# A change to a kernel

A Trainium2 kernel in raw Bass. Each change is traced through the code before it is run; then its result is given, and at the end why.

## The inputs

The reference program's inputs, by name, type and shape:

~~~text
x: float32 [16, 512, 256]
adj: float32 [16, 512, 512]
L0_gnn_Wv: float32 [256, 256]
L0_gnn_bv: float32 [256]
L0_gnn_aw: float32 [512, 1]
L0_gnn_ab: float32 [1]
L0_gnn_Wk: float32 [3, 256, 256]
L0_gnn_bk: float32 [3, 256]
L1_gnn_Wq_w: float32 [256, 256]
L1_gnn_Wq_b: float32 [256]
L1_gnn_Wk_w: float32 [256, 256]
L1_gnn_Wk_b: float32 [256]
L1_gnn_Wv_w: float32 [256, 256]
L1_gnn_Wv_b: float32 [256]
~~~

## The kernel

This version passes the check below. Parts that the changes do not touch are left out, as marked.

~~~python
import concourse.bass as bass
from concourse import mybir
from contextlib import ExitStack
def gnn_two_layer_kernel(nc, x, x_t, adj_t, w0_all, wv0, bv0, aw, ab, bk0, wq_bq, wk, wv_t,
                         bq_row, bk_row, bk_col, bv1, out):
    f32 = mybir.dt.float32
    f32r = mybir.dt.float32r
    ALU = mybir.AluOpType
    ACT = mybir.ActivationFunctionType
    P = 128
    B, N, D = x.shape
    T = N // P
    C = D // P
    E = D + 2
    NEG_SLOPE = 0.2
    EPS = 1e-5
    FIRST_LOOPED, LAST_LOOPED = 2, B - 3
# ... lines 18 to 20 left out
    with ctx:
        def sb(name, shape, dt=f32):
            return ctx.enter_context(nc.sbuf_tensor(name, shape, dt))
        def sem(name, n=None):
            if n is None:
                return ctx.enter_context(nc.semaphore(name))
            return [ctx.enter_context(nc.semaphore(f"{name}_{t}")) for t in range(n)]
# ... lines 28 to 32 left out
        w_hi = sb("w_hi", [P, C, 2 * D + E], f32r)
        w_lo = sb("w_lo", [P, C, 2 * D + E], f32r)
        m_hi = sb("m_hi", [P, C, D], f32r)
        m_lo = sb("m_lo", [P, C, D], f32r)
# ... lines 37 to 40 left out
        g_bias = sb("g_bias", [P, C])
# ... lines 42 to 52 left out
        alpha = sb("alpha", [P, T, N])
        e2 = sb("e2", [P, 2, N])
        alpha_hi = sb("alpha_hi", [P, 2, T, N], f32r)
        alpha_lo = sb("alpha_lo", [P, 2, T, N], f32r)
# ... lines 57 to 64 left out
        x1t_hi = sb("x1t_hi", [P, C, N], f32r)
        x1t_lo = sb("x1t_lo", [P, C, N], f32r)
        g_hi = sb("g_hi", [P, C, N], f32r)
        g_lo = sb("g_lo", [P, C, N], f32r)
# ... lines 69 to 77 left out
        mv1 = sb("mv1", [P, T, 2])
# ... lines 79 to 81 left out
        rstd1 = sb("rstd1", [P, T])
# ... lines 83 to 85 left out
        r2 = shared[:, 1024:2048].rearrange("p (t d) -> p t d", t=T)
        out_sb = shared[:, 2048:3072].rearrange("p (t d) -> p t d", t=T)
        p_full = shared[:, 3072:5120].rearrange("p (t n) -> p t n", t=T)
        w_raw = shared[:, 0:2 * (2 * D + E)].rearrange("p (c n) -> p c n", c=C)
        at = 2 * (2 * D + E)
# ... lines 91 to 109 left out
        ps = [ctx.enter_context(nc.psum_tensor(f"bank{i}", [P, N], f32)) for i in range(8)]
        SCORES = [ps[0], ps[1], ps[2], ps[7]]
# ... lines 112 to 114 left out
        SI = ps[7]
        TY1 = [ps[6], ps[0], ps[1], ps[2]]
        PV = [ps[3], ps[6], ps[4], ps[5]]
        X1T = [ps[0], ps[1]]
        G = [ps[2], ps[3]]
        V = [ps[6], ps[4], ps[5], ps[7]]
        M = [ps[4], ps[5]]
# ... lines 122 to 135 stand in the diff
        w12_done, w0s_done, si_done = sem("w12_done"), sem("w0s_done"), sem("si_done")
        ty2_done, ty1_done, pv_done = sem("ty2_done"), sem("ty1_done"), sem("pv_done")
        scores_done, x1t_done = sem("scores_done"), sem("x1t_done")
        g_done, v_done = sem("g_done"), sem("v_done")
        xw1_ready, y2_hi_ready, y1_hi_ready = sem("xw1_ready"), sem("y2_hi_ready"), sem("y1_hi_ready")
        exps_ready, x1_ready, out_ready = sem("exps_ready"), sem("x1_ready"), sem("out_ready")
        p_exp_ready, p_hi_ready = sem("p_exp_ready"), sem("p_hi_ready")
        x1t_hi_ready, g_hi_ready, v_hi_ready = sem("x1t_hi_ready"), sem("g_hi_ready"), sem("v_hi_ready")
        u0_ready, y2_lo_ready, sj_slope_ready = sem("u0_ready"), sem("y2_lo_ready"), sem("sj_slope_ready")
        sum0_ready, inv0_ready = sem("sum0_ready"), sem("inv0_ready")
        y1_ready, y1_lo_ready = sem("y1_ready"), sem("y1_lo_ready")
        max_ready, alpha_ready = sem("max_ready"), sem("alpha_ready")
        p_ready, p_lo_ready = sem("p_ready"), sem("p_lo_ready")
        h_ready, r_ready, stats0_ready, mv0_ready = sem("h_ready"), sem("r_ready"), sem("stats0_ready"), sem("mv0_ready")
        inv1_ready, r2_ready, stats1_ready, mv1_ready = sem("inv1_ready"), sem("r2_ready"), sem("stats1_ready"), sem("mv1_ready")
        x1t_lo_ready, g_lo_ready, v_lo_ready = sem("x1t_lo_ready"), sem("g_lo_ready"), sem("v_lo_ready")
        gamma_ready = sem("gamma_ready")
        xt_hi_ready, xt_lo_ready = sem("xt_hi_ready"), sem("xt_lo_ready")
        alpha_hi_ready, alpha_lo_ready = sem("alpha_hi_ready"), sem("alpha_lo_ready")
        var0_ready, rstd0_ready = sem("var0_ready"), sem("rstd0_ready")
        var1_ready, rstd1_ready, shift1_ready = sem("var1_ready"), sem("rstd1_ready"), sem("shift1_ready")
        x1_bv_ready = sem("x1_bv_ready")
        passed = sem("passed")
        block = ctx.enter_context(nc.Block())
        class Step:
            def __init__(self, eng, pair, it, values):
                self.eng, self.pair, self.it, self.values = eng, pair, it, values
# ... lines 163 to 166 left out
            def tile(self, k, t):
                n = T * (self.it + k) + t + 1
                if self.pair is None:
                    return n
                return self.value(n, lambda: self.pair * (2 * T) + n)
            def chunk(self, k, c):
                return self.tile(k, (c + 1) * (T // 2) - 1)
            def done(self, k):
                return self.tile(k, T - 1)
            def loads(self, k):
                n = 16 * ((self.it + k) // 2 + 1)
                if self.pair is None:
                    return n
                return self.value(("loads", n), lambda: self.pair * 16 + n)
            def stores(self, k):
                n = 16 * (self.it + k + 1)
                if self.pair is None:
                    return n
                return self.value(("stores", n), lambda: self.pair * 32 + n)
            def live(self, k):
                return self.pair is not None or 0 <= self.it + k < B
            def is_step(self, it):
                return self.pair is None and self.it == it
            def slot(self, k):
                return (self.it + k) % 2
            def graph(self, k):
                return self.it + k if self.pair is None else self.pair * 2 + (self.it + k)
        def steps(eng, step, first):
            for it in range(first, FIRST_LOOPED):
                step(Step(eng, None, it, {}))
            with eng.Fori(1, PAIRS + 1) as pair:
                values = {}
                step(Step(eng, pair, 0, values))
                step(Step(eng, pair, 1, values))
            for it in range(LAST_LOOPED + 1, B + 1):
                step(Step(eng, None, it, {}))
        def wait(eng, semaphore, count):
            if not isinstance(count, int) or count > 0:
                eng.wait_ge(semaphore, count)
        @block.sync
        def _(sp):
# ... lines 208 to 216 left out
            load(w_raw[:, :, 0:D], w0_all[1].rearrange("(p c) n -> p c n", c=C), w12_loaded)
            load(w_raw[:, :, D:2 * D], w0_all[2].rearrange("(p c) n -> p c n", c=C), w12_loaded)
# ... lines 219 to 222 left out
            load(w_raw[:, :, 2 * D:3 * D], w0_all[0].rearrange("(p c) n -> p c n", c=C), w0_loaded)
# ... lines 224 to 236 left out
            def step(at):
                if at.live(0) and at.live(2):
                    wait(sp, xt_lo_ready, at.done(0))
# ... lines 240 to 242 left out
                if at.is_step(B):
                    rows = out[B - 1].rearrange("(p t) d -> p t d", t=T)
                    for half in range(2):
                        some = slice(half * T // 2, (half + 1) * T // 2)
                        wait(sp, out_ready, at.chunk(-1, half))
                        sp.dma_start(rows[:, some, :], out_sb[:, some, :]).then_inc(out_stored, 16)
                elif at.live(-1):
                    wait(sp, out_ready, at.done(-1))
                    sp.dma_start(out[at.graph(-1)].rearrange("(p t) d -> p t d", t=T),
                                 out_sb).then_inc(out_stored, 16)
# ... lines 253 to 256 left out
            sp.wait_ge(out_stored, 16 * (B + 1))
        @block.tensor
        def _(pe):
            def product(dst, terms):
                for n, (stationary, moving) in enumerate(terms):
                    width = moving.shape[-1]
                    last = pe.matmul(dst[:, 0:width], stationary, moving,
                                     start=(n == 0), stop=(n == len(terms) - 1))
                return last
# ... lines 266 to 279 stand in the diff
                        arrive(j)
                    terms = ((a_hi, y_hi), (a_lo, y_hi), (a_hi, y_lo))
                    for n, (a, y) in enumerate(terms):
                        last = pe.matmul(dst[:, 0:y.shape[-1]], a[:, j, nodes(t)], y[:, j, :],
                                         start=(j == 0 and n == 0), stop=(j == T - 1 and n == 2))
                return last
            def ty2(at):
                def alpha_tile(j):
                    wait(pe, alpha_lo_ready, at.tile(1, j))
                wait(pe, y2_lo_ready, at.done(1))
                a_hi, a_lo = alpha_hi[:, at.slot(1), :, :], alpha_lo[:, at.slot(1), :, :]
                for t in range(T):
                    if t == T - 1:
                        if at.live(0):
                            wait(pe, p_exp_ready, at.done(0))
                        else:
                            wait(pe, exps_ready, at.done(1))
                    elif at.is_step(-1) and t == 1:
                        pe.wait_ge(m_copied, 3)
                    aggregate(TY2[t], a_hi, a_lo, y2_hi, y2_lo, t,
                              arrive=alpha_tile if t == 0 else None).then_inc(ty2_done, 1)
            def xw(at, tiles, parts=("w12", "w0s")):
                x_hi, x_lo = (x1t_hi, x1t_lo) if at.is_step(-1) else (xt_hi, xt_lo)
                if 0 in tiles:
                    wait(pe, xt_lo_ready, at.done(2))
                for t in tiles:
# ... lines 306 to 319 stand in the diff
                        if "w0s" in parts:
                            last0s = pe.matmul(to0s[:, 0:E], x_part, w_part[:, c, 2 * D:2 * D + E], start=start, stop=stop)
                    if "w12" in parts:
                        last12.then_inc(w12_done, 1)
                    if "w0s" in parts:
                        last0s.then_inc(w0s_done, 1)
            def si_rows(at):
                wait(pe, u0_ready, at.done(2))
                for t in range(T):
                    column = u0[:, at.slot(2), t, D + 1:D + 2]
                    last = pe.transpose(SI[:, nodes(t)], column.to_broadcast([P, P]), ident[:, :])
                last.then_inc(si_done, T)
            def ty1(at, t):
                def y1_tile(j):
                    wait(pe, y1_lo_ready, at.tile(1, j))
                if t in (0, 2) and at.live(2) and not at.is_step(-1):
                    wait(pe, y2_lo_ready, at.tile(2, t // 2))
                aggregate(ty1_bank(at, t), alpha_hi[:, at.slot(1), :, :], alpha_lo[:, at.slot(1), :, :], y1_hi, y1_lo, t,
                          arrive=y1_tile if t == 0 else None).then_inc(ty1_done, 1)
            def pv(at, t, sources=range(T)):
                def p_tile(j):
                    wait(pe, p_lo_ready, at.tile(0, j))
                if t == 0:
                    if at.live(2):
                        wait(pe, y2_lo_ready, at.tile(2, 2))
                    elif at.live(1):
                        wait(pe, y1_ready, at.tile(1, 0))
                elif t == 1 and at.live(1):
                    wait(pe, h_ready, at.tile(1, 0))
                elif t == 2 and at.live(2):
                    wait(pe, y2_lo_ready, at.done(2))
                last = aggregate(PV[t], p_hi, p_lo, v_hi, v_lo, t, sources, p_tile if t == 0 else None)
# ... lines 352 to 379 stand in the diff
                        wait(pe, exps_ready, at.tile(2, T - 1))
                    product(V[t], [
                        (s[:, c, nodes(t)], m[:, c, :])
                        for c in range(C) for s, m in ((x1t_hi, wv_hi), (x1t_hi, wv_lo), (x1t_lo, wv_hi))
                    ]).then_inc(v_done, 1)
            def step(at):
                if at.is_step(-2):
                    first_step(at)
                    return
                if at.is_step(-1):
# ... lines 390 to 400 left out
                pv(at, 0)
                si_rows(at)
                pv(at, 1)
                x1_transposes(at)
                pv(at, 2)
                pv(at, 3)
# ... lines 407 to 415 stand in the diff
                si_rows(at)
                xw(at, (3,), ("w12",))
            def layer1_weights(at):
                pe.wait_ge(wqk_loaded, 16 * 3)
                pe.wait_ge(y2_lo_ready, T)
                for c in range(C):
                    product(M[c], [(wk_raw[:, o, nodes(c)], wq_raw[:, o, :]) for o in range(C)])
                for c in range(C):
                    last = product(M[0][:, E + c:E + c + 1], [(wq_raw[:, o, nodes(c)], bk_c[:, o:o + 1]) for o in range(C)])
                last.then_inc(m_done, 1)
# ... lines 426 to 437 left out
            def closing_step(at):
                if at.live(0):
                    scores(at)
                if at.live(1):
                    ty2(at)
                    pv(at, 0)
                    for t in range(T):
                        ty1(at, t)
                    pv(at, 1)
                    pv(at, 2)
                    x1_transposes(at)
                    pv(at, 3)
# ... lines 450 to 458 stand in the diff
        def _(act):
            def step(at):
                s0, s1, s2 = at.slot(0), at.slot(1), at.slot(2)
                def exp_p(t):
                    wait(act, scores_done, at.tile(0, t))
                    wait(act, gamma_ready, at.tile(0, t))
                    wait(act, p_lo_ready, at.tile(-1, t))
                    act.activation(p_full[:, t, :], SCORES[t][:, :], ACT.Exp,
                                   bias=gamma[:, t:t + 1]).then_inc(p_exp_ready, 1)
                def hi_p(t):
                    wait(act, p_ready, at.tile(0, t))
                    if t == 0:
                        wait(act, pv_done, at.done(-1))
                    act.activation(p_hi[:, t, :], p_full[:, t, :], ACT.Copy).then_inc(p_hi_ready, 1)
# ... lines 473 to 481 left out
                if at.live(1):
                    for t in range(T):
                        wait(act, y1_ready, at.tile(1, t))
                        if t == 0:
                            wait(act, ty1_done, at.done(0))
                        act.activation(y1_hi[:, t, :], y1[:, t % 2, :], ACT.Copy).then_inc(y1_hi_ready, 1)
                def xw_tile(t):
                    wait(act, w12_done, at.tile(2, t))
                    if t == 0:
                        wait(act, y1_ready, at.done(1))
                    act.activation(xw1[:, t, :], xw_banks(at, t)[0][:, 0:D], ACT.Copy).then_inc(xw1_ready, 1)
                    act.activation(y2_hi[:, t, 0:D], xw_banks(at, t)[0][:, D:2 * D], ACT.Copy).then_inc(y2_hi_ready, 1)
# ... lines 494 to 504 stand in the diff
                            wait(act, shift1_ready, at.chunk(-1, t // 2))
                        norm = act.activation(out_sb[:, t, :], r2[:, t, :], ACT.Identity,
                                              scale=rstd1[:, t:t + 1], bias=shift1[:, t:t + 1])
                        if t % 2 == 1:
# ... lines 509 to 514 stand in the diff
                            wait(act, si_done, at.done(2))
                            wait(act, sj_slope_ready, at.done(2))
                        wait(act, alpha_lo_ready, at.tile(1, t))
                        act.activation(alpha[:, t, :], SI[:, :], ACT.Exp, bias=u0[:, s2, t, D:D + 1])
                        if t < 2:
                            wait(act, max_ready, at.tile(1, t + 2))
                        else:
                            wait(act, max_ready, at.tile(2, t - 2))
                        act.activation(e2[:, t % 2, :], SI[:, :], ACT.Exp, scale=NEG_SLOPE,
                                       bias=sj_slope[:, t:t + 1]).then_inc(exps_ready, 1)
                if at.live(0):
                    exps(0)
                if at.live(1):
                    for c in range(C):
                        wait(act, x1t_done, at.chunk(1, c))
                        if c == 0:
                            wait(act, scores_done, at.done(0))
                        act.activation(x1t_hi[:, c, :], X1T[c][:, :], ACT.Copy).then_inc(x1t_hi_ready, T // C)
# ... lines 533 to 554 stand in the diff
                            wait(act, pv_done, at.done(0))
                        act.activation(v_hi[:, t, 0:D], V[t][:, 0:D], ACT.Copy).then_inc(v_hi_ready, 1)
            act.wait_ge(ones_made, 2)
            steps(act, step, -2)
        @block.vector
        def _(dve):
            def split_lo(dst, src, hi):
                return dve.tensor_tensor(dst, src, plain(hi), ALU.subtract)
            dve.wait_ge(xt_loaded[0], 16)
            dve.tensor_copy(xt_hi[:, :, :], xt[:, 0, :, :]).then_inc(xt_hi_ready, T)
            dve.wait_ge(xt_hi_ready, T)
# ... lines 566 to 574 stand in the diff
            for n, (dst, row, half) in enumerate(wanted):
                dve.scalar_tensor_tensor(dots[:, n, :], row, 1.0, aw_row[:, half * D:(half + 1) * D],
# ... lines 577 to 586 stand in the diff
            dve.tensor_tensor(u0_bias[:, D:D + 1], zc[:, 2:3], ab_col, ALU.add).then_inc(setup_step, 1)
            dve.tensor_tensor(u0_bias[:, 0:D], u0_bias[:, 0:D], bk0_rows[:, 2 * D:3 * D], ALU.add).then_inc(setup_step, 1)
            layer0_steps = len(wanted) + 5
            dve.wait_ge(setup_step, layer0_steps)
            dve.wait_ge(consts_made, 4)
            dve.tensor_copy(y2_hi[:, :, D:E], one_zero[:, :, :]).then_inc(ones_made, 1)
            dve.tensor_copy(v_hi[:, :, D:E], one_zero[:, :, :]).then_inc(ones_made, 1)
# ... lines 594 to 597 left out
            def y2_lo_tile(at, t):
                wait(dve, y2_hi_ready, at.tile(2, t))
                split_lo(y2_lo[:, t, :], xw_banks(at, t)[0][:, D:2 * D], y2_hi[:, t, 0:D]).then_inc(y2_lo_ready, 1)
            def sj_slopes(at):
                wait(dve, u0_ready, at.done(2))
                wait(dve, exps_ready, at.done(1))
                dve.tensor_scalar(sj_slope[:, :], u0[:, at.slot(2), :, D:D + 1].rearrange("p t o -> p (t o)"),
                                  NEG_SLOPE, None, ALU.mult).then_inc(sj_slope_ready, T)
            def xw_steps(at, tiles):
                for t in tiles:
                    u0_tile(at, t)
                    y2_lo_tile(at, t)
                if T - 1 in tiles:
                    sj_slopes(at)
            def step(at):
                s0, s1, s2 = at.slot(0), at.slot(1), at.slot(2)
                def p_mul(t):
                    if at.live(0):
                        wait(dve, p_exp_ready, at.tile(0, t))
                        dve.tensor_tensor(p_full[:, t, :], p_full[:, t, :], adj[:, s0, t, :],
                                          ALU.mult).then_inc(p_ready, 1)
                def p_split(t):
                    if at.live(0):
                        wait(dve, p_hi_ready, at.tile(0, t))
                        split_lo(p_lo[:, t, :], p_full[:, t, :], p_hi[:, t, :]).then_inc(p_lo_ready, 1)
# ... lines 623 to 628 left out
                def y1_full(t):
# ... lines 630 to 633 left out
                    dve.scalar_tensor_tensor(y1[:, t % 2, :], TY2[t][:, 0:D], inv0[:, t:t + 1], xw1[:, t, :],
                                             ALU.mult, ALU.add).then_inc(y1_ready, 1)
                def y1_split(t):
                    wait(dve, y1_hi_ready, at.tile(1, t))
                    split_lo(y1_lo[:, t, :], y1[:, t % 2, :], y1_hi[:, t, :]).then_inc(y1_lo_ready, 1)
# ... lines 639 to 659 left out
                if at.live(1):
                    y1_split(2)
                    y1_split(3)
                if at.is_step(-2):
                    y2_lo_tile(at, 0)
                    y2_lo_tile(at, 1)
# ... lines 666 to 672 stand in the diff
                    if at.live(2):
                        wait(dve, exps_ready, at.tile(2, t))
                        dve.tensor_tensor(alpha[:, t, :], alpha[:, t, :], e2[:, t % 2, :], ALU.max).then_inc(max_ready, 1)
                def a_mul(t):
                    if at.live(2):
                        wait(dve, max_ready, at.tile(2, t))
                        if t == 0:
                            wait(dve, adj_loaded[s2], at.loads(2))
                        dve.tensor_tensor(alpha[:, t, :], alpha[:, t, :], adj[:, s2, t, :],
                                          ALU.mult).then_inc(alpha_ready, 1)
                def h_sum(t):
                    if at.live(1):
# ... lines 685 to 687 left out
                        dve.scalar_tensor_tensor(h[:, t % 2, :], ty1_bank(at, t)[:, 0:D], inv0[:, t:t + 1], u0[:, s1, t, 0:D],
                                                 ALU.mult, ALU.add).then_inc(h_ready, 1)
                def residual0(t):
                    if at.live(1):
                        wait(dve, h_ready, at.tile(1, t))
                        if t == 0:
                            wait(dve, x_loaded[s1], at.loads(1))
                        wait(dve, x1_ready, at.tile(0, t))
# ... lines 696 to 701 left out
                def mean_var0(t):
                    if at.live(1):
                        wait(dve, stats0_ready, at.tile(1, t))
                        wait(dve, x1_ready, at.tile(0, t))
                        dve.sem_inc(passed, 1)
                        dve.bn_aggr(mv0[:, t, :], stats0[:, t, :]).then_inc(mv0_ready, 1)
                def norm0(t):
                    if at.live(1):
                        if t == 0:
                            wait(dve, x1_bv_ready, at.done(0))
                            wait(dve, x1t_done, at.done(0))
                        if t % 2 == 0:
                            wait(dve, rstd0_ready, at.chunk(1, t // 2))
                        dve.tensor_scalar(x1[:, t, :], r[:, t, :], mv0[:, t, 0:1], rstd0[:, t:t + 1],
                                          ALU.subtract, ALU.mult).then_inc(x1_ready, 1)
# ... lines 717 to 720 left out
                def residual1(t):
                    if at.live(0):
                        wait(dve, inv1_ready, at.tile(0, t))
                        wait(dve, x1_bv_ready, at.tile(0, t))
                        wait(dve, out_ready, at.done(-1))
                        dve.scalar_tensor_tensor(r2[:, t, :], PV[t][:, 0:D], inv1[:, t:t + 1], x1_bv[:, t, :],
                                                 ALU.mult, ALU.add).then_inc(r2_ready, 1)
                def stat1(t):
                    if at.live(0):
                        wait(dve, r2_ready, at.tile(0, t))
                        dve.bn_stats(stats1[:, t, :], r2[:, t, :]).then_inc(stats1_ready, 1)
                def mean_var1(t):
                    if at.live(0):
                        wait(dve, stats1_ready, at.tile(0, t))
                        wait(dve, shift1_ready, at.chunk(-1, t // 2))
                        dve.sem_inc(passed, 1)
                        dve.bn_aggr(mv1[:, t, :], stats1[:, t, :]).then_inc(mv1_ready, 1)
# ... lines 738 to 742 left out
                mean_var0(0)
                h_sum(2)
                stat0(1)
                residual0(2)
                mean_var0(1)
                h_sum(3)
                stat0(2)
                residual0(3)
# ... lines 751 to 764 stand in the diff
                if at.live(0):
                    a_max(0)
                inverse1(1)
                residual1(1)
                mean_var1(0)
                if at.live(1):
                    for c in range(C):
                        wait(dve, x1t_hi_ready, at.chunk(1, c))
                        split_lo(x1t_lo[:, c, :], X1T[c][:, :], x1t_hi[:, c, :]).then_inc(x1t_lo_ready, T // C)
# ... lines 774 to 779 stand in the diff
                residual1(2)
                a_mul(0)
                mean_var1(1)
                stat1(2)
                a_max(1)
                inverse1(3)
                a_mul(1)
                residual1(3)
# ... lines 788 to 800 stand in the diff
                        wait(dve, v_hi_ready, at.tile(1, t))
                        dve.tensor_tensor(gamma[:, t:t + 1], V[t][:, D:D + 1], gamma_bias[:, :], ALU.add).then_inc(gamma_ready, 1)
                        split_lo(v_lo[:, t, :], V[t][:, 0:D], v_hi[:, t, 0:D]).then_inc(v_lo_ready, 1)
                        if t == 0:
                            a_mul(3)
                else:
                    a_mul(3)
                if at.is_step(-2):
                    dve.wait_ge(w1_loaded, 16 * 4)
# ... lines 810 to 815 stand in the diff
            def hi(dst, src):
                return pool.tensor_scalar(dst, src, 1.0, 0.0, ALU.mult, ALU.add)
            pool.memset(ident[:, :], 0.0).then_inc(consts_made, 1)
            pool.memset(minus_half[:, :], -0.5).then_inc(consts_made, 1)
            pool.memset(wvt_raw[:, :, D + 1:E], 0.0)
            pool.memset(one_zero[:, :, 0:1], 1.0)
# ... lines 822 to 825 left out
            def inverse_deviation(at, k, pair, mv, mv_ready, var, var_ready, rstd, rstd_ready, read, tile):
                a, b = 2 * pair, 2 * pair + 2
                wait(pool, mv_ready, at.tile(k, b - 1))
                wait(pool, read, at.tile(k - 1, tile))
                pool.sem_inc(passed, 1)
                pool.tensor_scalar(var[:, a:b], mv[:, a:b, 1:2].rearrange("p t o -> p (t o)"), EPS, None,
                                   ALU.add).then_inc(var_ready, T // 2)
                wait(pool, var_ready, at.chunk(k, pair))
                pool.tensor_tensor(rstd[:, a:b], var[:, a:b], minus_half[:, a:b], ALU.pow).then_inc(rstd_ready, T // 2)
            def layer0_scale(at, pair):
# ... lines 836 to 841 stand in the diff
                    last = pool.tensor_scalar(shift1[:, t:t + 1], mv1[:, t, 0:1], rstd1[:, t:t + 1], -1.0,
                                              ALU.mult, ALU.mult)
                last.then_inc(shift1_ready, T // 2)
            def xt_split(at):
                x_hi, x_lo = (x1t_hi, x1t_lo) if at.is_step(-1) else (xt_hi, xt_lo)
                wait(pool, xt_loaded[at.slot(2)], at.loads(2))
                if at.is_step(-1):
                    wait(pool, xt_lo_ready, at.done(1))
                else:
                    wait(pool, w0s_done, at.done(1))
                pool.sem_inc(passed, 1)
# ... lines 853 to 855 left out
                wait(pool, xt_hi_ready, at.done(2))
                for c in range(C):
                    split = pool.tensor_tensor(x_lo[:, c, :], xt[:, at.slot(2), c, :], plain(x_hi[:, c, :]), ALU.subtract)
                split.then_inc(xt_lo_ready, T)
            def weights1_split():
                pool.wait_ge(m_copied, 3)
                pool.wait_ge(w1_loaded, 16 * 4)
                pool.sem_inc(passed, 1)
                hi(wvt_raw[:, :, D:D + 1], m_raw[:, :, D:D + 1]).then_inc(wk_bq_placed, 1)
                hi(m_hi[:, :, :], m_raw[:, :, 0:D])
                pool.wait_ge(wk_bq_placed, 1)
                pool.sem_inc(passed, 1)
                hi(wv_hi[:, :, :], wvt_raw).then_inc(w1_hi_made, 1)
                pool.wait_ge(w1_hi_made, 1)
                pool.tensor_tensor(m_lo[:, :, :], m_raw[:, :, 0:D], plain(m_hi[:, :, :]), ALU.subtract)
                pool.tensor_tensor(wv_lo[:, :, :], wvt_raw, plain(wv_hi[:, :, :]), ALU.subtract).then_inc(w1_split, 1)
            def alpha_split(at, t):
                wait(pool, alpha_ready, at.tile(1, t))
                wait(pool, ty1_done, at.done(-1))
                pool.sem_inc(passed, 1)
                hi(alpha_hi[:, at.slot(1), t, :], alpha[:, t, :]).then_inc(alpha_hi_ready, 1)
                wait(pool, alpha_hi_ready, at.tile(1, t))
                pool.tensor_tensor(alpha_lo[:, at.slot(1), t, :], alpha[:, t, :], plain(alpha_hi[:, at.slot(1), t, :]),
                                   ALU.subtract).then_inc(alpha_lo_ready, 1)
            def step(at):
# ... lines 881 to 888 stand in the diff
                    layer1_scale(at, 0)
                    layer1_scale(at, 1)
                if at.live(0):
                    if at.is_step(0):
                        pool.wait_ge(w1_split, 1)
                    for t in range(T):
                        wait(pool, x1_ready, at.tile(0, t))
# ... lines 896 to 901 left out
def kernel(**inputs):
# ... lines 903 to 908 left out
    B, N, D = x.shape
    x_t = x.reshape(B, 128, N // 128, D).transpose(0, 3, 2, 1).reshape(B, D, N)
    adj_t = adj.reshape(B, 128, N // 128, N).transpose(0, 3, 2, 1).reshape(B, N, N)
# ... lines 912 to 924 left out
    args.append(nc.dram_tensor("out_dram", (B, N, D), _mybir.dt.float32, kind="ExternalOutput").ap())
# ... lines 926 to 928 left out
~~~

## The check

Each version is built for the chip and then run in the instruction-level simulator with its race detector on. The run must end, and the outputs must be finite and agree with the reference within bounds. A version can fail by a data race, a semaphore race, a deadlock, NaN or inf, wrong values, a read of memory that it has not written, or a refusal by the build. The simulator fills memory that was never written with NaN and refuses most reads of bytes that still belong to an earlier tile.

## Change 1, to the kernel above

~~~diff
--- before.py
+++ after.py
@@ -122,14 +122,16 @@
         def ty1_bank(at, t):
             return TY2[t] if at.is_step(-1) else TY1[t]
         def xw_banks(at, t):
-            n = t % 2 if at.is_step(-1) else t
+            n = 0 if at.is_step(-1) and t == 2 else t
             return XW12[n], XW0S[n]
         w12_loaded, w0_loaded, wa_loaded = sem("w12_loaded"), sem("w0_loaded"), sem("wa_loaded")
         wqk_loaded, w1_loaded = sem("wqk_loaded"), sem("w1_loaded")
         adj_loaded, x_loaded, xt_loaded = sem("adj_loaded", 2), sem("x_loaded", 2), sem("xt_loaded", 2)
         out_stored = sem("out_stored")
         consts_made = sem("consts_made")
+        w12_hi_made, w0s_hi_made = sem("w12_hi_made"), sem("w0s_hi_made")
         w12_split, w0s_split = sem("w12_split"), sem("w0s_split")
+        alpha3_hi_made, alpha3_split = sem("alpha3_hi_made"), sem("alpha3_split")
         m_done, m_copied, wk_bq_placed = sem("m_done"), sem("m_copied"), sem("wk_bq_placed")
         w1_hi_made, w1_split, setup_step = sem("w1_hi_made"), sem("w1_split"), sem("setup_step")
         ones_made = sem("ones_made")
@@ -266,14 +268,19 @@
             def nodes(t):
                 return slice(t * P, (t + 1) * P)
             def scores(at):
-                wait(pe, g_lo_ready, at.done(0))
+                wait(pe, g_hi_ready, at.done(0))
                 for t in range(T):
                     if t == T - 1:
                         wait(pe, v_lo_ready, at.done(0))
-                    product(SCORES[t], [
-                        (s[:, c, nodes(t)], m[:, c, :])
-                        for c in range(C) for s, m in ((g_hi, x1t_hi), (g_hi, x1t_lo), (g_lo, x1t_hi))
-                    ]).then_inc(scores_done, 1)
+                    for c in range(C):
+                        pe.matmul(SCORES[t][:, :], g_hi[:, c, nodes(t)], x1t_hi[:, c, :], start=(c == 0), stop=False)
+                        pe.matmul(SCORES[t][:, :], g_hi[:, c, nodes(t)], x1t_lo[:, c, :], start=False, stop=False)
+                    if t == 0:
+                        wait(pe, g_lo_ready, at.done(0))
+                    for c in range(C):
+                        last = pe.matmul(SCORES[t][:, :], g_lo[:, c, nodes(t)], x1t_hi[:, c, :],
+                                         start=False, stop=(c == C - 1))
+                    last.then_inc(scores_done, 1)
             def aggregate(dst, a_hi, a_lo, y_hi, y_lo, t, sources=range(T), arrive=None):
                 for j in sources:
                     if arrive is not None:
@@ -306,14 +313,21 @@
                     if at.is_step(-1):
                         if t == 0:
                             wait(pe, y2_lo_ready, at.tile(1, 1))
-                        elif t > 1:
-                            wait(pe, y2_lo_ready, at.tile(2, t - 2))
+                        elif t == 2:
+                            wait(pe, y2_lo_ready, at.tile(2, 0))
+                        elif t == 3:
+                            wait(pe, h_ready, at.tile(1, 2))
                     elif t == 2:
                         wait(pe, y1_ready, at.done(1))
                     to12, to0s = xw_banks(at, t)
                     passes = [(s[:, c, nodes(t)], w, c) for c in range(C)
                               for s, w in ((x_hi, w_hi), (x_hi, w_lo), (x_lo, w_hi))]
                     for n, (x_part, w_part, c) in enumerate(passes):
+                        if at.is_step(-2) and t == 0 and n % 3 == 0:
+                            if "w12" in parts:
+                                pe.wait_ge(w12_split, c + 1)
+                            if "w0s" in parts:
+                                pe.wait_ge(w0s_split, c + 1)
                         start, stop = n == 0, n == len(passes) - 1
                         if "w12" in parts:
                             last12 = pe.matmul(to12[:, :], x_part, w_part[:, c, 0:2 * D], start=start, stop=stop)
@@ -352,28 +366,36 @@
                 if T - 1 in sources:
                     last.then_inc(pv_done, 1)
             def x1_transposes(at):
-                wait(pe, x1_ready, at.done(1))
+                wait(pe, h_ready, at.done(1))
+                if at.is_step(-1):
+                    wait(pe, y2_lo_ready, at.tile(2, 2))
                 for c in range(C):
                     for t in range(T):
+                        if c == 0:
+                            wait(pe, x1_ready, at.tile(1, t))
                         last = pe.transpose(X1T[c][:, nodes(t)], x1[:, t, nodes(c)], ident[:, :])
                     last.then_inc(x1t_done, T // C)
             def g_product(at):
                 if at.is_step(-1):
                     pe.wait_ge(w1_split, 1)
                 for cc in range(C):
-                    wait(pe, x1t_lo_ready, at.chunk(1, cc))
+                    wait(pe, x1t_hi_ready, at.chunk(1, cc))
                     for c in range(C):
                         if cc == 0 and c == 1 and at.live(0):
                             wait(pe, r2_ready, at.tile(0, 0))
-                        terms = ((m_hi, x1t_hi), (m_hi, x1t_lo), (m_lo, x1t_hi))
-                        for n, (s, m) in enumerate(terms):
-                            last = pe.matmul(G[c][:, :], s[:, cc, nodes(c)], m[:, cc, :],
-                                             start=(cc == 0 and n == 0), stop=(cc == C - 1 and n == 2))
+                        pe.matmul(G[c][:, :], m_hi[:, cc, nodes(c)], x1t_hi[:, cc, :], start=(cc == 0), stop=False)
+                        pe.matmul(G[c][:, :], m_lo[:, cc, nodes(c)], x1t_hi[:, cc, :], start=False, stop=False)
+                    wait(pe, x1t_lo_ready, at.chunk(1, cc))
+                    for c in range(C):
+                        last = pe.matmul(G[c][:, :], m_hi[:, cc, nodes(c)], x1t_lo[:, cc, :],
+                                         start=False, stop=(cc == C - 1))
                         if cc == C - 1:
                             last.then_inc(g_done, T // C)
             def v_product(at):
                 for t in range(T):
                     if t < T - 1:
+                        if at.is_step(-1) and t == 1:
+                            wait(pe, y2_lo_ready, at.done(2))
                         if at.live(0):
                             wait(pe, r2_ready, at.tile(0, t + 1))
                     elif at.live(2):
@@ -407,9 +429,7 @@
                 g_product(at)
                 v_product(at)
             def first_step(at):
-                pe.wait_ge(w12_split, 2)
                 xw(at, (0, 1), ("w12",))
-                pe.wait_ge(w0s_split, 2)
                 xw(at, range(T), ("w0s",))
                 xw(at, (2,), ("w12",))
                 pe.wait_ge(consts_made, 4)
@@ -450,9 +470,9 @@
                     g_product(at)
                     v_product(at)
                 elif at.live(0):
-                    for sources in (range(T - 1), range(T - 1, T)):
+                    for j in range(T):
                         for t in range(T - 1):
-                            pv(at, t, sources)
+                            pv(at, t, (j,))
                     pv(at, T - 1)
             steps(pe, step, -2)
         @block.scalar
@@ -494,11 +514,12 @@
                 if at.live(2):
                     xw_tile(0)
                     xw_tile(1)
-                    xw_tile(2)
+                    if not at.is_step(-2):
+                        xw_tile(2)
                     if at.is_step(-1):
                         xw_tile(3)
                 if at.live(-1):
-                    for t in range(T):
+                    for t in range(T // 2 if at.is_step(B) else T):
                         if t == 0:
                             wait(act, out_stored, at.stores(-2))
                         if t % 2 == 0:
@@ -509,6 +530,13 @@
                             norm.then_inc(out_ready, T // 2)
                 if at.live(0) and at.live(2):
                     xw_tile(3)
+                def g_tiles():
+                    if at.is_step(-1):
+                        act.wait_ge(m_copied, 3)
+                    for c in range(C):
+                        wait(act, g_done, at.chunk(1, c))
+                        act.activation(g_hi[:, c, :], G[c][:, :], ACT.Identity,
+                                       bias=g_bias[:, c:c + 1]).then_inc(g_hi_ready, T // C)
                 def exps(t):
                     if at.live(2):
                         if t == 0:
@@ -533,22 +561,21 @@
                 if not at.live(0):
                     exps(0)
                 if at.is_step(-2):
+                    xw_tile(2)
                     xw_tile(3)
                 exps(1)
                 exps(2)
+                if at.live(1):
+                    g_tiles()
                 exps(3)
                 if at.is_step(-2):
                     act.wait_ge(m_done, 1)
                     act.activation(g_bias[:, :], M[0][:, E:E + C], ACT.Copy).then_inc(m_copied, 1)
                     for c in range(C):
                         act.activation(m_raw[:, c, :], M[c][:, 0:D + 1], ACT.Copy).then_inc(m_copied, 1)
-                if at.live(1):
-                    if at.is_step(-1):
-                        act.wait_ge(m_copied, 3)
-                    for c in range(C):
-                        wait(act, g_done, at.chunk(1, c))
-                        act.activation(g_hi[:, c, :], G[c][:, :], ACT.Identity,
-                                       bias=g_bias[:, c:c + 1]).then_inc(g_hi_ready, T // C)
+                    wait(act, alpha_ready, at.done(2))
+                    act.activation(alpha_hi[:, s2, T - 1, :], alpha[:, T - 1, :], ACT.Copy).then_inc(alpha3_hi_made, 1)
+                if at.live(1):
                     for t in range(T):
                         wait(act, v_done, at.tile(1, t))
                         if t == 0:
@@ -566,9 +593,10 @@
             split_lo(xt_lo[:, :, :], xt[:, 0, :, :], xt_hi[:, :, :]).then_inc(xt_lo_ready, T)
             dve.wait_ge(w12_loaded, 16 * 2)
             w12, w0s = slice(0, 2 * D), slice(2 * D, 2 * D + E)
-            dve.tensor_copy(w_hi[:, :, w12], w_raw[:, :, w12]).then_inc(w12_split, 1)
-            dve.wait_ge(w12_split, 1)
-            split_lo(w_lo[:, :, w12], w_raw[:, :, w12], w_hi[:, :, w12]).then_inc(w12_split, 1)
+            for c in range(C):
+                dve.tensor_copy(w_hi[:, c, w12], w_raw[:, c, w12]).then_inc(w12_hi_made, 1)
+                dve.wait_ge(w12_hi_made, c + 1)
+                split_lo(w_lo[:, c, w12], w_raw[:, c, w12], w_hi[:, c, w12]).then_inc(w12_split, 1)
             dve.wait_ge(wa_loaded, 16 * 4)
             wanted = [(w_raw[:, c, 3 * D + half:3 * D + half + 1], wv0_raw[:, c, :], half) for c in range(C) for half in range(2)]
             wanted += [(zc[:, half:half + 1], bv0_row, half) for half in range(2)]
@@ -577,10 +605,10 @@
                                          ALU.mult, ALU.mult, accum_out=dst).then_inc(setup_step, 1)
             dve.wait_ge(w0_loaded, 16 * 2)
             dve.wait_ge(setup_step, len(wanted))
-            dve.tensor_copy(w_hi[:, :, w0s], w_raw[:, :, w0s]).then_inc(w0s_split, 1)
+            dve.tensor_copy(w_hi[:, :, w0s], w_raw[:, :, w0s]).then_inc(w0s_hi_made, 1)
             dve.tensor_tensor(u0_bias[:, 0:D], bk0_rows[:, 0:D], bk0_rows[:, D:2 * D], ALU.add).then_inc(setup_step, 1)
-            dve.wait_ge(w0s_split, 1)
-            split_lo(w_lo[:, :, w0s], w_raw[:, :, w0s], w_hi[:, :, w0s]).then_inc(w0s_split, 1)
+            dve.wait_ge(w0s_hi_made, 1)
+            split_lo(w_lo[:, :, w0s], w_raw[:, :, w0s], w_hi[:, :, w0s]).then_inc(w0s_split, C)
             dve.memset(u0_bias[:, D:E], 0.0).then_inc(setup_step, 1)
             dve.tensor_tensor(zc[:, 2:3], zc[:, 0:1], zc[:, 1:2], ALU.add).then_inc(setup_step, 1)
             dve.wait_ge(setup_step, len(wanted) + 3)
@@ -666,7 +694,6 @@
                     for t in range(T):
                         u0_tile(at, t)
                     sj_slopes(at)
-                    y2_lo_tile(at, 2)
                 elif at.live(2):
                     xw_steps(at, (0, 1) if at.is_step(-1) else (0, 1, 2))
                 def a_max(t):
@@ -751,14 +778,21 @@
                 mean_var0(2)
                 stat0(3)
                 if at.is_step(-1):
+                    mean_var0(3)
+                    norm0(0)
+                    norm0(1)
                     xw_steps(at, (2,))
-                norm0(0)
-                mean_var0(3)
-                norm0(1)
-                if at.live(2) and not at.is_step(-2):
+                    norm0(2)
+                    norm0(3)
                     xw_steps(at, (3,))
-                norm0(2)
-                norm0(3)
+                else:
+                    norm0(0)
+                    mean_var0(3)
+                    norm0(1)
+                    if at.live(0) and at.live(2):
+                        xw_steps(at, (3,))
+                    norm0(2)
+                    norm0(3)
                 inverse1(0)
                 residual1(0)
                 stat1(0)
@@ -774,6 +808,7 @@
                 if not at.live(0):
                     a_max(0)
                 if at.is_step(-2):
+                    y2_lo_tile(at, 2)
                     y2_lo_tile(at, 3)
                 inverse1(2)
                 stat1(1)
@@ -788,13 +823,13 @@
                 mean_var1(2)
                 stat1(3)
                 a_max(2)
-                a_mul(2)
-                mean_var1(3)
                 if at.live(1):
                     for c in range(C):
                         wait(dve, g_hi_ready, at.chunk(1, c))
                         dve.scalar_tensor_tensor(g_lo[:, c, :], G[c][:, :], g_bias[:, c:c + 1], plain(g_hi[:, c, :]),
                                                  ALU.add, ALU.subtract).then_inc(g_lo_ready, T // C)
+                a_mul(2)
+                mean_var1(3)
                 a_max(3)
                 if at.live(1):
                     for t in range(T):
@@ -810,6 +845,15 @@
                     dve.scalar_tensor_tensor(dots[:, 6, :], bq_b, 1.0, bk_b, ALU.mult, ALU.mult,
                                              accum_out=gamma_bias[:, :]).then_inc(setup_step, 1)
                     dve.wait_ge(setup_step, layer0_steps + 1)
+                    dve.wait_ge(alpha3_hi_made, 1)
+                    split_lo(alpha_lo[:, s2, T - 1, :], alpha[:, T - 1, :], alpha_hi[:, s2, T - 1, :]).then_inc(alpha3_split, 1)
+                if at.is_step(B):
+                    wait(dve, out_ready, at.chunk(-1, 0))
+                    wait(dve, rstd1_ready, at.chunk(-1, 1))
+                    for t in range(T // 2, T):
+                        norm = dve.tensor_scalar(out_sb[:, t, :], r2[:, t, :], mv1[:, t, 0:1], rstd1[:, t:t + 1],
+                                                 ALU.subtract, ALU.mult)
+                    norm.then_inc(out_ready, T // 2)
             steps(dve, step, -2)
         @block.gpsimd
         def _(pool):
@@ -836,6 +880,8 @@
                 inverse_deviation(at, 1, pair, mv0, mv0_ready, var0, var0_ready, rstd0, rstd0_ready, x1_ready, 2 * pair + 1)
             def layer1_scale(at, pair):
                 inverse_deviation(at, -1, pair, mv1, mv1_ready, var1, var1_ready, rstd1, rstd1_ready, out_ready, T - 1)
+                if at.is_step(B) and pair == 1:
+                    return
                 wait(pool, rstd1_ready, at.chunk(-1, pair))
                 pool.sem_inc(passed, 1)
                 for t in range(2 * pair, 2 * pair + 2):
@@ -881,8 +927,15 @@
                 if at.live(2) and not (at.pair is None and at.it == -2):
                     xt_split(at)
                 if at.live(1):
-                    for t in range(T):
+                    for t in range(T - 1):
                         alpha_split(at, t)
+                    if at.is_step(-1):
+                        pool.wait_ge(alpha3_split, 1)
+                        wait(pool, alpha_lo_ready, at.tile(1, T - 2))
+                        pool.sem_inc(alpha_hi_ready, 1)
+                        pool.sem_inc(alpha_lo_ready, 1)
+                    else:
+                        alpha_split(at, T - 1)
                 if at.is_step(-1):
                     weights1_split()
                 if at.live(-1):
~~~

### Trace

1. The hunks, in order.
- `xw_banks`: at step -1, t=0,1,2,3 now give n=0,1,0,3. Four semaphores are added.
- `scores`: the g_lo wait moves inside t=0.
- `xw`: a new wait for t=3 at step -1, and per-chunk split waits at step -2.
- `x1_transposes`, `g_product`, `v_product`: waits are made finer or added.
- `first_step` loses two waits. The closing `pv` runs one source at a time.
- ACT: xw_tile(2) at step -2 moves later, step B normalises two tiles only, `g_tiles` moves before exps(3), and ACT writes alpha_hi tile 3 at step -2.
- DVE: w_hi/w_lo by chunk, y2_lo tile 2 later, a new norm0/xw order at step -1, g_lo before a_mul(2), alpha_lo tile 3, and the last two output tiles.
- Pool: skips shift1 of pair 1 of layer 1 at step B and replaces alpha_split(3) at step -1.

2. Weight splits. D=256 and C=2 follow from `2 * D` filling a 512-column bank. DVE copies chunk c, waits `w12_hi_made, c + 1`, then its split increments w12_split to 1 and 2. PE waits `c + 1` at n=0 and n=3 of t=0, before either chunk's w_hi or w_lo is used. The w0s split adds C=2 in one go after w0s_hi_made, and PE waits 1 and then 2. The end value of each old semaphore is still 2 and still means all done, so an unseen wait for 2 keeps its meaning. The two waits removed from `first_step` are replaced.

3. Banks of XW12, XW0S and TY2 are in left-out lines. The printed waits suggest XW12 = 6,1,3,4, XW0S = 0,2,7,5 and TY2 = 3,4,5,7. TY1[0]=ps6 waits y2_lo tile 0, PV[0]=ps3 waits tile 2, PV[2]=ps4 waits all, and TY2[3] waits the readers of ps7. This is inference, not a printed fact.

4. Could xw t=3 at step -1 overwrite a TY2 bank before h_sum reads it? On the inferred map n=3 is ps4 and ps5, which are TY2[1] and TY2[2]. `wait(pe, h_ready, at.tile(1, 2))` is h_ready>=3, so h_sum(0..2) have read them. The later user V[1]=ps4 is held by the new `y2_lo_ready, at.done(2)` at t == 1, and V[2]=ps5 follows it. t=2 reuses n=0 (ps6, ps0) behind y2_lo tile(2,0); that DVE instruction comes after u0_tile(0) and after ACT's y2_hi.

5. Could that h_ready wait deadlock? It does if PE issues xw(3) before ty1(2). The PE order of step -1 stands in left-out lines 426 to 437. DVE reaches xw_steps(2) only after h_sum(3), so on the DVE side all four ty1 products precede it and nothing printed closes a cycle. The PE side stays open as a residual risk.

6. X1T is ps0 and ps1. In a steady step they were TY1[1] and TY1[2], read by h_sum, and `h_ready, at.done(1)` covers both. Previously x1_ready done also covered xw tile 3; its banks do not include ps0 or ps1 on the map, and pv(2) has its own y2_lo wait for ps4. At step -1 tile 2 uses ps0, and y2_lo tile(2,2) is waited for. x1 tiles are waited for one by one at c=0, and c=1 follows in PE order.

7. DVE at step -1: mean_var0(3), norm0(0), norm0(1), xw_steps(2), norm0(2), norm0(3), xw_steps(3). rstd0 chunk 1 needs mv0 tile 3, already issued. The y2_lo tile 2 wait of the transposes depends on ACT xw_tile(2), not on the transposes. No cycle. si_rows writes ps7 after u0_ready done(2), and u0_tile(3) comes after h_sum(3), which read TY2[3].

8. `scores`: t=0 writes only ps0 before the g_lo wait. ps2 is G[0], still read by DVE for g_lo, but SCORES[2] is written after `wait(pe, g_lo_ready, at.done(0))`. x1t_lo was already waited for by PE in g_product. Start is set on c=0's first matmul only, stop on the last; both c terms of all three products remain.

9. `g_product`: per cc, G[0] and G[1] get m_hi·x1t_hi and m_lo·x1t_hi, then the lo term. The groups lie in different banks, so neither start clears the other's written bits, in line with the zero region that the Trainium skill gives under "PSUM — Partial Sum Buffer". G[1]=ps3 is PV[0]; the r2_ready wait still stands at cc=0, c=1, before its first matmul.

10. ACT `g_tiles` between exps(2) and exps(3), DVE g_lo between a_max(2) and a_max(3). exps(2) needs max_ready tile 0; a_max(0) is earlier on DVE than any g_lo. g_done needs x1t_lo, also earlier. exps(3) needs a_max(1), issued before g_lo. V[3] needs exps(3), which does not wait for v. PE reaches g_done without exps(3). No cycle. g_hi's old readers are the scores and DVE's g_lo, which the scores waited for, and ACT waited `scores_done` at x1t_hi. At step -1, m_copied reaches 3 during step -2.

11. alpha tile 3. At step -2, s2=0: ACT waits alpha_ready 4, writes alpha_hi slot 0; DVE waits alpha3_hi_made, writes alpha_lo. DVE's a_mul(3) is in the else branch, before that wait. m_done needs y2_lo 4, and both remaining tiles are issued before it. At step -1 slot(1)=0, so names and slots agree. Pool waits alpha3_split and alpha_lo_ready>=3, then increments both counters from 3 to 4. Could a sequencer increment run ahead of Pool's tile 2 and satisfy a wait early? `wait(pool, alpha_lo_ready, at.tile(1, T - 2))` closes that, and alpha_lo 3 implies alpha_hi 3. ACT's next write of alpha tile 3 waits alpha_lo_ready 4.

12. First step on ACT: exps(0), then xw_tile(2), xw_tile(3). exps(0) needs si_done and sj_slope, which wait for neither of those two. DVE does a_max(0), then y2_lo 2 and 3. PE's layer1_weights waits y2_lo_ready T, so M in ps4 and ps5 is written late enough.

13. Step B. ACT writes tiles 0 and 1 after out_stored, and out_ready becomes T(B-1)+2. DVE waits that and rstd1 chunk 1, then writes tiles 2 and 3 and adds 2. The order of increments is fixed, so SP's chunk waits have one meaning. The out_sb storage is free through ACT's wait. mv1 and r2 are complete through mv1_ready and r2_ready on the way to rstd1. Pool's early return drops only shift1 chunk 1, which no printed line then reads. (r2-mean)*rstd equals scale and shift. Fp32 pointer scalars in SBUF are legal.

14. Closing pv: j=0..3, t=0..2. p_tile(j) is awaited at t=0 and PE is in order for t=1,2. Start is set only at j=0, and pv_done increments only at j=3, tiles 0, 1, 2. V's banks are free since scores waited v_lo. Correct.

15. Weighing: no fault follows from the printed lines. The riskiest new access is xw tile 3 at step -1 into n=3, closed by `wait(pe, h_ready, at.tile(1, 2))` on the inferred bank map. A wrong map would give a race, and an unfavourable hidden PE order a deadlock. The forecast is a pass.

Verdict before the run: it passes the check (chance of passing: 85 in 100).

### Result

The version passed the check.

## Why change 1 passed

A near version failed with a semaphore race:

~~~text
SemaphoreRace: PE (I-265) waits for semaphore $173 alpha_lo_ready >= 3, which can be met by Pool (I-4012) (incremented it to 3) and also by Pool (I-4015) (incremented it to 4): on hardware the wait may pass after either.
~~~

From that version to this one:

~~~diff
--- before.py
+++ after.py
@@ -368,4 +368,6 @@
             def x1_transposes(at):
                 wait(pe, h_ready, at.done(1))
+                if at.is_step(-1):
+                    wait(pe, y2_lo_ready, at.tile(2, 2))
                 for c in range(C):
                     for t in range(T):
@@ -930,4 +932,5 @@
                     if at.is_step(-1):
                         pool.wait_ge(alpha3_split, 1)
+                        wait(pool, alpha_lo_ready, at.tile(1, T - 2))
                         pool.sem_inc(alpha_hi_ready, 1)
                         pool.sem_inc(alpha_lo_ready, 1)
~~~

The fragile place is Pool's replacement for `alpha_split(at, T - 1)` at step -1. Pool issues tile 2's `tensor_tensor`, whose completion raises `alpha_lo_ready` to 3, and then two bare `pool.sem_inc` calls stand in for tile 3, which ACT and DVE split.

A bare increment with neither a wait that covers the instruction before it nor an explicit drain between the two is not that instruction's completion signal. "PSUM — Partial Sum Buffer" says that the sequencer waits only for earlier instructions to be dispatched, so an increment placed after one can fire while that one is in flight. `alpha3_split` orders only tile 3.

Between tile 2's split and the increment of `alpha_lo_ready`, the near version had only the wait for `alpha3_split` and the other bare increment, and neither waits for tile 2's split. Its message names PE's wait `alpha_lo_ready >= 3`, met by Pool I-4012 (to 3) and by I-4015 (to 4). By the counts, these are tile 2's `then_inc` and `pool.sem_inc(alpha_lo_ready, 1)`. The other added line, in `x1_transposes`, waits on `y2_lo_ready`, which the message does not name. PE could then read an unfinished `alpha_lo` tile 2.

`wait(pool, alpha_lo_ready, at.tile(1, T - 2))` is a wait for 3 at step -1, so the bare increment can only make 4. It covers `alpha_hi_ready` too, since tile 2's subtract is issued only after that counter reached 3.

The rule behind the message is that an increment which a `>=` wait does not count, and which could meet it in place of a counted one, must be ordered after that wait or after the increments that the wait counts.

On a chip. No chip run of this version is shown, and a pass in the simulator leaves that open.

The trace in hindsight. The forecast was right. Step 11 decided it: it asked whether the sequencer's increment could run ahead of Pool's tile 2 and quoted the line that prevents it, with the right counts, 3 then 4. Step 15 still ranked a different place, the `xw` tile 3 bank, as the riskiest.

Steps 3, 4 and 6 rested on an inferred map of `XW12`, `XW0S` and `TY2`, and step 5 on the left-out PE order. The pass settles, in the simulator, that no deadlock and no reported bank race follow there; it does not confirm the map.

To carry over. When a bare `sem_inc` on Pool takes the place of an instruction's completion increment, check that the same queue first waits for the previous count, or that the bare increment is otherwise ordered after the increments that make that count or after every wait for it, so that the bare increment cannot supply a count that belongs to unfinished work.
